# A change to a kernel

A Trainium2 kernel in Tile for eight cores. Each change is traced through the code before it is run; then its result is given, and at the end why.

## The inputs

From the reference program:

~~~python
kernel_name = 'mk_pixart_resid_d1_seqx_r2_48d257'
~~~

The reference program's inputs, by name, type and shape, before any split over the cores:

~~~text
x: bfloat16 [8, 512, 512]
ctx_1024: bfloat16 [8, 512, 512]
cond_1024: bfloat16 [8, 512]
L0_xcond_fusion_W: bfloat16 [512, 1024]
L0_xcond_fusion_b: bfloat16 [512]
L0_xcond_ln_gamma: bfloat16 [512]
L0_xcond_ln_beta: bfloat16 [512]
L0_ffn_W_fc: bfloat16 [2048, 512]
L0_ffn_ln_w: bfloat16 [2048]
L0_ffn_ln_b: bfloat16 [2048]
L0_ffn_W_proj: bfloat16 [512, 2048]
~~~

## The kernel

This version passes the check below. Lines that stand in the diff are not repeated here, as marked.

~~~python
import concourse.bass as bass
import concourse.tile as tile
from concourse import mybir
from concourse.masks import make_identity
AF = mybir.ActivationFunctionType
# ... lines 6 to 11 stand in the diff
        "x": (MESH, None, None),
        "L0_xcond_fusion_W": (MESH, None),
        "L0_xcond_fusion_b": (MESH,),
        "L0_ffn_W_fc": (MESH, None),
        "L0_ffn_W_proj": (None, MESH),
        "L0_ffn_ln_w": (MESH,),
        "L0_ffn_ln_b": (MESH,),
    }
def kernel(tc, ins, outs):
    nc = tc.nc
    out = outs[0]
    x, ctx, cond = ins["x"], ins["ctx_1024"], ins["cond_1024"]
    gam, bet = ins["L0_xcond_ln_gamma"], ins["L0_xcond_ln_beta"]
    GROUPS = [list(range(8))]
    pid = nc.sync.partition_id()
    with tc.sbuf_pool(name="cst", bufs=1) as cst, \
            tc.sbuf_pool(name="sm", bufs=4) as sm, \
            tc.psum_pool(name="pu", bufs=1) as pu:
        wk_cm = tc.sbuf_pool(name="wka", bufs=2)
        wk = wk_cm.__enter__()
        def ps_bf(tag="prep", bufs=1):
            return pu.tile([128, 1024], BF, name=tag, bufs=bufs)
        def ps_f(tag="prep", bufs=1):
            return pu.tile([128, 512], F32, name=tag, bufs=bufs)
        def ps_u(d):
            return ps_f("u%d" % d, 2)
        x_sb = cst.tile([128, 4, 512], BF, name="x_sb")
        xv = x[0].rearrange("(t p) d -> p t d", p=128)
        nc.scalar.dma_start(out=x_sb[:, 0:2, :], in_=xv[:, 0:2, :])
        nc.sync.dma_start(out=x_sb[:, 2:4, :], in_=xv[:, 2:4, :])
        ctx0 = wk.tile([128, 4, 512], BF, name="big0", bufs=1)
        nc.scalar.dma_start(out=ctx0[:], in_=ctx[0].rearrange("(t p) i -> p t i", p=128))
        lA = pid // 4 + 1
        rowu = (pid % 4) * 128
        wall = cst.tile([128, 2, 512], BF, name="wall")
        gcol = cst.tile([128, 4], BF, name="gcol")
        bcol_ = cst.tile([128, 4], BF, name="bcol")
        c0row = cst.tile([128, 512], BF, name="c0row")
        gb2 = cst.tile([128, 512], BF, name="gb2")
        nc.gpsimd.memset(c0row[:], 0.0)
        nc.gpsimd.memset(gb2[:], 0.0)
        cbc = cst.tile([128, 3], BF, name="cbc")
        wfu = cst.tile([64, 2, 512], BF, name="wfu")
        fc_mine = cst.tile([128, 2, 512], BF, name="fc_mine")
        pr_mine = cst.tile([128, 4, 256], BF, name="pr_mine")
        lnw = cst.tile([128, 2], BF, name="lnw")
        lnb = cst.tile([128, 2], BF, name="lnb")
        def ld(o, i):
# ... lines 60 to 74 stand in the diff
        ld(lnb[:], ins["L0_ffn_ln_b"].rearrange("(t p) -> p t", p=128))
        ident = cst.tile([128, 128], BF, name="ident")
        make_identity(nc, ident[:])
        identf = cst.tile([128, 128], F32, name="identf")
        ones = cst.tile([128, 512], BF, name="ones")
        nc.vector.memset(ones[:], 1.0)
        warm = sm.tile([128, 1], BF, name="warm", bufs=1)
        nc.scalar.activation(warm[:], ones[:, 0:1], AF.Sigmoid)
# ... lines 83 to 92 stand in the diff
        nc.vector.memset(inv2048[:], 1.0 / 2048)
        onesf = cst.tile([128, 128], F32, name="onesf")
        nc.gpsimd.memset(onesf[:], 1.0)
        mhalf = cst.tile([128, 8], F32, name="mhalf")
        nc.gpsimd.memset(mhalf[:], -0.5)
        dg = cst.tile([128, 4, 128], BF, name="dg")
        gf = cst.tile([128, 4], F32, name="gf")
        cT_m = cst.tile([128, 2, 4, 128], BF, name="cT_m")
        fu_m = cst.tile([128, 2, 4, 64], BF, name="fu_m")
        cTA = cst.tile([128, 8, 4, 128], BF, name="cTA")
        cTB = cst.tile([128, 8, 4, 128], BF, name="cTB")
        fusT = cst.tile([128, 8, 2, 4, 64], BF, name="fusT")
        brow_m = cst.tile([2, 320], BF, name="brow_m")
        brow = cst.tile([128, 8, 320], BF, name="brow")
        nc.gpsimd.memset(brow[:], 0.0)
        nbt = {}
        for i in range(8):
            nbt[i] = cst.tile([128, 256], BF, name="nbt%d" % i)
        fcT_m = cst.tile([128, 4, 256], BF, name="fcT_m")
        fcT = cst.tile([128, 8, 4, 256], BF, name="fcT")
        prT_m = cst.tile([128, 2, 512], BF, name="prT_m")
        prT = cst.tile([128, 8, 2, 512], BF, name="prT")
        asum_m = cst.tile([128, 2], F32, name="asum_m")
        asum = cst.tile([128, 8, 2], F32, name="asum")
        cc_m = cst.tile([128, 4, 2], F32, name="cc_m")
        ccg = cst.tile([128, 8, 4, 2], F32, name="ccg")
        with tc.collective(replica_groups=GROUPS, sems=8,
                           shared_outs=[cTA[:], cTB[:], fusT[:], brow[0:2], fcT[:], prT[:], asum[:], ccg[:]]) as cc:
            S = cc.sems
            def gather(dst, src, pat, sem):
                cc.remote_dma_broadcast_einops(dst, src, remote_sem=sem, repeat=pat)
                cc.wait_inc(sem, 16, acquire=[dst])
            def rstd_of(var, n):
                ve = sm.tile([128, 4], F32, name="ve")
                nc.vector.tensor_scalar(ve[:, 0:n], var, 1e-5, None, ALU.add)
# ... lines 128 to 155 stand in the diff
                    for k in range(4):
                        nc.tensor.transpose(p[:, k * 128:(k + 1) * 128], wall[:, u, k * 128:(k + 1) * 128], ident[:])
                else:
                    for i in range(2):
# ... lines 160 to 191 stand in the diff
                    o = i * 256
                    for k in range(4):
                        rhs = wT[:, u, o + k * n:o + (k + 1) * n].rearrange("p (o f) -> p o f", o=1).to_broadcast([128, 4, n])
                        nc.tensor.matmul(q[:, o:o + 4 * n], ng[:, k:k + 1].to_broadcast([128, 128]), rhs, start=(k == 0), stop=False)
                    for k in range(4):
# ... lines 197 to 209 stand in the diff
                p = ps_f()
                for u in range(2):
                    nc.tensor.matmul(p[0:2, u * 128:(u + 1) * 128], cb[:, u, :], ident[:], start=True, stop=False)
                    for k in range(4):
                        nc.tensor.matmul(p[0:2, u * 128:(u + 1) * 128], bt2[:, k, :], wT[:, u, k * 128:(k + 1) * 128], start=False, stop=(k == 3))
                nc.tensor.matmul(p[0:2, 256:320], cb[0:64, 2, :], ident[0:64, 0:64], start=True, stop=False)
                for i in range(8):
# ... lines 217 to 301 stand in the diff
                if l == 3:
                    return cTB[:, h, k, :]
                return cTA[:, (l - 1) * 4 + h, k, :]
            def bcol(l, h):
# ... lines 306 to 440 stand in the diff
            nc.scalar.activation(xn2[:], x2[:, t, :], AF.Identity, bias=nmr[:], scale=rs[:, 0:1])
            p = ps_bf("res%d" % (t % 2))
# ... lines 443 to 463 stand in the diff
                gg = g[:, s, hg * 4:hg * 4 + 4, :]
                for ip in range(2):
                    u = pu.tile([128, 2, 256], F32, name="u%d" % ip, bufs=2)
                    for i in range(2):
                        h = hg * 4 + ip * 2 + i
# ... lines 469 to 474 stand in the diff
                    sq = wk.tile([128, 4, 256], BF, name="sqg")
# ... lines 476 to 490 stand in the diff
                    st = ps_f()
                    for b in range(2):
                        for q, acc in enumerate((accg, accq)):
                            for k in range(4):
                                nc.tensor.matmul(st[:, q * 2 + b:q * 2 + b + 1], acc[:, k, b * 128:(b + 1) * 128], inv2048[:], start=(k == 0), stop=(k == 3))
                    nm = sm.tile([128, 2], F32, name="nm")
                    nc.vector.tensor_scalar(nm[:], st[:, 0:2], -1.0, None, ALU.mult)
                    m2 = sm.tile([128, 2], F32, name="m2b")
                    nc.vector.tensor_tensor(m2[:], nm[:], nm[:], ALU.mult)
                    ve = sm.tile([128, 2], F32, name="veb")
                    nc.vector.scalar_tensor_tensor(ve[:], st[:, 2:4], 1e-5, m2[:], ALU.add, ALU.subtract)
                    rr = sm.tile([128, 2], F32, name="rrb")
                    nc.gpsimd.tensor_tensor(rr[:], ve[:], mhalf[:, 0:2], ALU.pow)
                o = ps_u(t % 2)
                for h in range(16):
                    nc.tensor.matmul(o[:], g[:, s, h, tb * 128:(tb + 1) * 128], prT[:, h // 2, h % 2, :], start=(h == 0), stop=(h == 15))
                t1 = wk.tile([128, 512], F32, name="t1")
                nc.vector.scalar_tensor_tensor(t1[:], c12[:, 0, :], nm[:, tb:tb + 1], o[:], ALU.mult, ALU.add)
                nc.vector.scalar_tensor_tensor(om[:, t, :], t1[:], rr[:, tb:tb + 1], x2c[:, t, :], ALU.mult, ALU.add)
                cc.remote_dma_broadcast_einops(og[:, :, t, :], om[:, t, :], remote_sem=S[t], repeat="R p f -> S p R f")
                cc.wait_inc(S[t], 16, acquire=[og[:, :, t, :]])
                eng = nc.sync if t % 2 == 0 else nc.scalar
                eng.dma_start(out=out[:, t * 128:(t + 1) * 128, :].rearrange("b p d -> p b d"), in_=og[:, :, t, :])
        wk_cm.__exit__(None, None, None)
~~~

## The check

Each version is built for the chip and then run in the instruction-level simulator with its race detector on. The run must end, and the outputs must be finite and agree with the reference within bounds. A version can fail by a data race, a semaphore race, a deadlock, NaN or inf, wrong values, a read of memory that it has not written, or a refusal by the build. The simulator fills memory that was never written with NaN and refuses most reads of bytes that still belong to an earlier tile. Tile gives a tile its slot at its first write; tiles of one tag take their slots in the order in which the code first writes them, while other ready work may be reordered; a deadlock over slots is found when the kernel is built. The race detector takes semaphore waits and drains, with what follows from them, as order. Queue order serves between TensorE's matmuls and transposes, except in the row-tile case below; on another engine it does not order a compute instruction's write after an earlier compute instruction's read, whatever the distance. It also counts as data races, when nothing orders them, two engines on one PSUM bank and 32-partition quadrant, reads included; two matmuls from different row tiles of one tiling mode into one bank and quadrant; and two Pool instructions in which different Q7 cores both read or both write the same 16 partitions, the cores being counted from each operand's start partition. A wait on an engine's compute instruction covers its earlier compute instructions. Most reads of SBUF or PSUM bytes last written under another tensor's name are refused, padding included.

## Change 1, to the kernel above

~~~diff
--- before.py
+++ after.py
@@ -6,6 +6,7 @@
 ALU = mybir.AluOpType
 BF = mybir.dt.bfloat16
 F32 = mybir.dt.float32
+ET = mybir.EngineType
 MESH = ("core_a", "core_b", "hbm")
 def input_shard_spec():
     return {
@@ -60,15 +61,15 @@
             nc.sync.dma_start(out=o, in_=i)
         ld(wall[:, 0, :], ctx[bass.ds(lA, 1), bass.ds(rowu, 128), :].rearrange("l p i -> p (l i)"))
         ld(gcol[:], gam.rearrange("(t p) -> p t", p=128))
-        ld(bcol_[:], bet.rearrange("(t p) -> p t", p=128))
         ld(c0row[0:1, :], cond[0:1, :])
+        ld(fc_mine[:], ins["L0_ffn_W_fc"].rearrange("(t p) d -> p t d", p=128))
+        ld(pr_mine[:], ins["L0_ffn_W_proj"].rearrange("(t p) h -> p t h", p=128))
         ld(wall[:, 1, :], ctx[3, bass.ds(rowu, 128), :])
         ld(wfu[:], ins["L0_xcond_fusion_W"].rearrange("p (l i) -> p l i", l=2))
+        ld(bcol_[:], bet.rearrange("(t p) -> p t", p=128))
         ld(cbc[:, 0:1], cond[bass.ds(lA, 1), bass.ds(rowu, 128)].rearrange("l p -> p l"))
         ld(cbc[:, 1:2], cond[3:4, bass.ds(rowu, 128)].rearrange("l p -> p l"))
         ld(cbc[0:64, 2:3], ins["L0_xcond_fusion_b"].rearrange("(p o) -> p o", o=1))
-        ld(fc_mine[:], ins["L0_ffn_W_fc"].rearrange("(t p) d -> p t d", p=128))
-        ld(pr_mine[:], ins["L0_ffn_W_proj"].rearrange("(t p) h -> p t h", p=128))
         ld(gb2[0:1, :], gam.rearrange("(o h) -> o h", o=1))
         ld(gb2[1:2, :], bet.rearrange("(o h) -> o h", o=1))
         ld(lnw[:], ins["L0_ffn_ln_w"].rearrange("(t p) -> p t", p=128))
@@ -83,10 +84,9 @@
         wp = ps_f("res1")
         for _ in range(6):
             nc.tensor.matmul(wp[:], ones[:, 0:128], ones[:], start=True, stop=True)
-        for t in range(4):
-            nc.tensor.matmul(wp[:], ones[:, 0:128], x_sb[:, t, :], start=True, stop=True)
-        for t in range(4):
-            nc.tensor.matmul(wp[:], ones[:, 0:128], ctx0[:, t, :], start=True, stop=True)
+        def keep_warm(n):
+            for _ in range(n):
+                nc.tensor.matmul(wp[:], ones[:, 0:128], ones[:], start=True, stop=True)
         inv512 = cst.tile([128, 1], BF, name="inv512")
         nc.vector.memset(inv512[:], 1.0 / 512)
         inv2048 = cst.tile([128, 1], BF, name="inv2048")
@@ -128,28 +128,44 @@
                 rs = sm.tile([128, 4], F32, name="rs")
                 nc.gpsimd.tensor_tensor(rs[:, 0:n], ve[:, 0:n], mhalf[:, 0:n], ALU.pow)
                 return rs
-            order = tc.manual_schedule(engines={mybir.EngineType.DVE, mybir.EngineType.Activation})
+            order = tc.manual_schedule(engines={ET.DVE, ET.Activation, ET.PE, ET.Pool})
             order.__enter__()
+            idh = cst.tile([128, 128], BF, name="idh")
+            cb = cst.tile([128, 3, 2], BF, name="cb")
+            bt2 = cst.tile([128, 4, 2], BF, name="bt2")
+            ng = cst.tile([128, 4], BF, name="ng")
+            wT = wk.tile([128, 3, 512], BF, name="wT", bufs=1)
+            W0 = cst.tile([128, 4, 512], BF, name="W0")
+            c12 = cst.tile([128, 2, 512], F32, name="c12")
+            xb = cst.tile([128, 4, 512], BF, name="xb")
+            wb = cst.tile([128, 2, 2], BF, name="wb")
+            lnwf = cst.tile([128, 2], F32, name="lnwf")
+            th = cst.tile([128, 2], F32, name="th")
+            nth = cst.tile([128, 2], F32, name="nth")
             st6 = sm.tile([128, 4, 6], F32, name="bst")
             mv = sm.tile([128, 4, 2], F32, name="mv")
             xn = wk.tile([128, 4, 512], BF, name="big1", bufs=1)
-            for t in range(4):
+            xT = {}
+            def bn(t):
                 nc.vector.bn_stats(st6[:, t, :], x_sb[:, t, :])
                 nc.vector.bn_aggr(mv[:, t, :], st6[:, t, :])
-                if t == 1:
-                    rs01 = rstd_of(mv[:, 0:2, 1], 2)
-            for t in range(2):
-                nc.vector.tensor_scalar(xn[:, t, :], x_sb[:, t, :], mv[:, t, 0:1], rs01[:, t:t + 1], ALU.subtract, ALU.mult)
-            rs23 = rstd_of(mv[:, 2:4, 1], 2)
-            W0 = cst.tile([128, 4, 512], BF, name="W0")
-            for kp in range(2):
+            def xnorm(t, rs):
+                nc.vector.tensor_scalar(xn[:, t, :], x_sb[:, t, :], mv[:, t, 0:1], rs[:, t % 2:t % 2 + 1], ALU.subtract, ALU.mult)
+            def w0_T(kp):
                 p = ps_bf(("prep", "res0")[kp])
                 for i in range(2):
                     for t in range(4):
                         nc.tensor.transpose(p[:, i * 512 + t * 128:i * 512 + (t + 1) * 128],
                                             ctx0[:, t, (kp * 2 + i) * 128:(kp * 2 + i + 1) * 128], ident[:])
-                nc.scalar.copy(W0[:, kp * 2:kp * 2 + 2, :], p[:])
-            wT = wk.tile([128, 3, 512], BF, name="wT", bufs=1)
+                return p
+            def xT_T(c):
+                xT[c] = cst.tile([128, 4, 256], BF, name="xT%d" % c)
+                p = ps_bf("u0", 2)
+                for k in range(4):
+                    for t in range(2):
+                        o = k * 256 + t * 128
+                        nc.tensor.transpose(p[:, o:o + 128], xn[:, 2 * c + t, k * 128:(k + 1) * 128], ident[:])
+                return p
             def row_T(u):
                 p = ps_bf("u1", 2)
                 if u < 2:
@@ -160,32 +176,44 @@
                         for k in range(4):
                             o = (i * 4 + k) * 64
                             nc.tensor.transpose(p[:, o:o + 64], wfu[:, i, k * 128:(k + 1) * 128], ident[0:64, 0:64])
-                nc.scalar.copy(wT[:, u, :], p[:, 0:512])
-            row_T(0)
-            row_T(1)
-            xT = {}
-            for c in range(2):
-                if c == 1:
-                    for t in range(2, 4):
-                        nc.vector.tensor_scalar(xn[:, t, :], x_sb[:, t, :], mv[:, t, 0:1], rs23[:, t - 2:t - 1], ALU.subtract, ALU.mult)
-                xT[c] = cst.tile([128, 4, 256], BF, name="xT%d" % c)
-                p = ps_bf("u0", 2)
-                for k in range(4):
-                    for t in range(2):
-                        o = k * 256 + t * 128
-                        nc.tensor.transpose(p[:, o:o + 128], xn[:, 2 * c + t, k * 128:(k + 1) * 128], ident[:])
-                nc.vector.tensor_copy(xT[c][:, 0:2, :], p[:, 0:512])
-                nc.scalar.copy(xT[c][:, 2:4, :], p[:, 512:1024])
-            row_T(2)
-            order.__exit__(None, None, None)
+                return p
+            bn(0)
+            bn(1)
+            rs01 = rstd_of(mv[:, 0:2, 1], 2)
+            bn(2)
+            xnorm(0, rs01)
+            xnorm(1, rs01)
+            bn(3)
+            rs23 = rstd_of(mv[:, 2:4, 1], 2)
+            pA, pB = w0_T(0), w0_T(1)
+            nc.scalar.copy(W0[:, 0:2, :], pA[:])
+            nc.vector.tensor_copy(W0[:, 2:4, :], pB[:])
+            p = xT_T(0)
+            nc.vector.tensor_copy(xT[0][:, 0:2, :], p[:, 0:512])
+            nc.scalar.copy(xT[0][:, 2:4, :], p[:, 512:1024])
+            keep_warm(2)
+            xnorm(2, rs23)
+            xnorm(3, rs23)
+            p = row_T(0)
+            nc.scalar.copy(wT[:, 0, :], p[:, 0:512])
+            p = xT_T(1)
+            nc.vector.tensor_copy(xT[1][:, 0:2, :], p[:, 0:512])
+            nc.scalar.copy(xT[1][:, 2:4, :], p[:, 512:1024])
+            for k, w in enumerate((fc_mine, pr_mine)):
+                junk = wk.tile([128, 1024], BF, name="qpos", bufs=1)
+                nc.scalar.activation(junk[:], w[:], AF.Abs, accum_out=asum_m[:, k:k + 1])
+            gather(asum[:], asum_m[:], "R p f -> S p R f", S[4])
+            nc.vector.tensor_copy(gf[:], gcol[:])
+            for h in range(4):
+                nc.vector.tensor_scalar(dg[:, h, :], ident[:], gf[:, h:h + 1], None, ALU.mult)
+            nc.vector.tensor_scalar(ng[:], gcol[:], -1.0 / 512, None, ALU.mult)
+            nc.vector.tensor_copy(identf[:], ident[:])
+            nc.vector.tensor_scalar(idh[:], ident[:], 0.5, None, ALU.mult)
             for i in range(8):
                 nc.gpsimd.memset(nbt[i][:], 0.0)
-            cb = cst.tile([128, 3, 2], BF, name="cb")
-            bt2 = cst.tile([128, 4, 2], BF, name="bt2")
             nc.gpsimd.memset(cb[:], 0.0)
             nc.gpsimd.memset(bt2[:], 0.0)
-            ng = cst.tile([128, 4], BF, name="ng")
-            def prep_unit(u, dst):
+            def unit(u, dst):
                 q = ps_f("u1", 2)
                 n, parts = (128, 1) if u < 2 else (64, 2)
                 for i in range(parts):
@@ -197,13 +225,7 @@
                         sl = slice(o + k * n, o + (k + 1) * n)
                         nc.tensor.matmul(q[:, sl], dg[:, k, :], wT[:, u, sl], start=False, stop=(k == 3))
                 nc.scalar.copy(dst, q[:])
-            def prep_ctx():
-                nc.vector.tensor_copy(gf[:], gcol[:])
-                for h in range(4):
-                    nc.vector.tensor_scalar(dg[:, h, :], ident[:], gf[:, h:h + 1], None, ALU.mult)
-                nc.vector.tensor_scalar(ng[:], gcol[:], -1.0 / 512, None, ALU.mult)
-                prep_unit(0, cT_m[:, 0, :, :])
-                gather(cTA[:], cT_m[:, 0, :, :], "R p k f -> S p R k f", S[0])
+            def bias_rows():
                 nc.vector.tensor_copy(cb[:, 0:2, 0], cbc[:, 0:2])
                 nc.vector.tensor_copy(cb[0:64, 2, 0:1], cbc[0:64, 2:3])
                 nc.vector.tensor_copy(bt2[:, :, 1], bcol_[:])
@@ -217,85 +239,75 @@
                     nc.tensor.matmul(p[0:2, 256:320], bt2[:, i % 4, :], wT[:, 2, i * 64:(i + 1) * 64], start=False, stop=(i == 7))
                 nc.vector.tensor_copy(brow_m[:], p[0:2, 0:320])
                 gather(brow[0:2, :, :], brow_m[:], "R p f -> S p R f", S[3])
-            def prep_ctx2():
-                prep_unit(1, cT_m[:, 1, :, :])
-                gather(cTB[:], cT_m[:, 1, :, :], "R p k f -> S p R k f", S[1])
-                prep_unit(2, fu_m[:])
-                gather(fusT[:], fu_m[:], "R p l k f -> S p R l k f", S[2])
-            def prep_asum():
-                for k, w in enumerate((fc_mine, pr_mine)):
-                    junk = wk.tile([128, 1024], BF, name="qpos", bufs=1)
-                    nc.scalar.activation(junk[:], w[:], AF.Abs, accum_out=asum_m[:, k:k + 1])
-                gather(asum[:], asum_m[:], "R p f -> S p R f", S[4])
-            c12 = cst.tile([128, 2, 512], F32, name="c12")
-            xb = cst.tile([128, 4, 512], BF, name="xb")
-            def prep_ffn():
-                nc.vector.tensor_copy(identf[:], ident[:])
-                idh = cst.tile([128, 128], BF, name="idh")
-                nc.vector.tensor_scalar(idh[:], ident[:], 0.5, None, ALU.mult)
+            def thresholds():
                 as2 = sm.tile([128, 2], F32, name="as2")
                 nc.vector.tensor_reduce(as2[:], asum[:].rearrange("p r f -> p f r"), mybir.AxisListType.X, ALU.add)
                 thp = ps_f()
                 nc.tensor.matmul(thp[:, 0:2], onesf[:], as2[:], start=True, stop=True)
-                th = cst.tile([128, 2], F32, name="th")
-                nth = cst.tile([128, 2], F32, name="nth")
                 nc.vector.tensor_scalar(th[:], thp[:, 0:2], 0.5 / (2048 * 512), 0.5e-6, ALU.mult, ALU.add)
                 nc.vector.tensor_scalar(th[:], th[:], 1.0 + 2.0 ** -22, None, ALU.mult)
                 nc.vector.tensor_scalar(nth[:], th[:], -1.0, None, ALU.mult)
-                sg = {}
-                for w, src in enumerate((fc_mine, pr_mine)):
-                    for i, b in enumerate((nth, th)):
-                        if i == 0:
-                            sgt = wk.tile([128, 2, 1024], BF, name="big%d" % w, bufs=1)
-                        sg[w, i] = sgt[:, i, :]
-                        nc.scalar.activation(sg[w, i], src[:].rearrange("p a b -> p (a b)"), AF.Sign, bias=b[:, w:w + 1])
-                def sgn_T(p, po, w, o):
-                    for i in range(2):
-                        nc.tensor.matmul(p[:, po:po + 128], sg[w, i][:, o:o + 128], idh[:], start=(i == 0), stop=(i == 1))
-                for kp in range(2):
-                    p = ps_f()
-                    for k in range(2):
-                        for t in range(2):
-                            sgn_T(p, k * 256 + t * 128, 0, t * 512 + (kp * 2 + k) * 128)
-                    nc.scalar.copy(fcT_m[:, kp * 2:kp * 2 + 2, :], p[:])
-                gather(fcT[:], fcT_m[:], "R p k f -> S p R k f", S[5])
-                prQ = wk.tile([128, 2, 512], BF, name="prQ", bufs=1)
-                wb = cst.tile([128, 2, 2], BF, name="wb")
+            sg = {}
+            def signs(w, i):
+                if i == 0:
+                    sg[w] = wk.tile([128, 2, 1024], BF, name="big%d" % w, bufs=1)
+                src = (fc_mine, pr_mine)[w]
+                nc.scalar.activation(sg[w][:, i, :], src[:].rearrange("p a b -> p (a b)"), AF.Sign, bias=(nth, th)[i][:, w:w + 1])
+            def sgn_T(p, po, w, o):
+                for i in range(2):
+                    nc.tensor.matmul(p[:, po:po + 128], sg[w][:, i, o:o + 128], idh[:], start=(i == 0), stop=(i == 1))
+            def fc_T(kp):
+                p = ps_f()
+                for k in range(2):
+                    for t in range(2):
+                        sgn_T(p, k * 256 + t * 128, 0, t * 512 + (kp * 2 + k) * 128)
+                nc.scalar.copy(fcT_m[:, kp * 2:kp * 2 + 2, :], p[:])
+                if kp == 1:
+                    gather(fcT[:], fcT_m[:], "R p k f -> S p R k f", S[5])
+            def ln_cols():
                 nc.vector.tensor_copy(wb[:, :, 0], lnw[:])
                 nc.vector.tensor_copy(wb[:, :, 1], lnb[:])
-                lnwf = cst.tile([128, 2], F32, name="lnwf")
                 nc.vector.tensor_copy(lnwf[:], lnw[:])
-                for j in range(2):
-                    p = ps_f()
-                    for t in range(4):
-                        sgn_T(p, t * 128, 1, t * 256 + j * 128)
-                    nc.scalar.copy(prQ[:, j, :], p[:])
-                    nc.scalar.mul(prT_m[:, j, :], p[:], lnwf[:, j:j + 1])
-                gather(prT[:], prT_m[:], "R p j f -> S p R j f", S[6])
+            prQd = {}
+            def pr_T(j):
+                p = ps_f()
+                if j == 0:
+                    prQd[0] = wk.tile([128, 2, 512], BF, name="qpos", bufs=1)
+                prQ = prQd[0]
+                for t in range(4):
+                    sgn_T(p, t * 128, 1, t * 256 + j * 128)
+                nc.scalar.copy(prQ[:, j, :], p[:])
+                nc.scalar.mul(prT_m[:, j, :], p[:], lnwf[:, j:j + 1])
+                if j == 1:
+                    gather(prT[:], prT_m[:], "R p j f -> S p R j f", S[6])
+            def cc_cols():
                 ccp = ps_f()
+                prQ = prQd[0]
                 for dt in range(4):
                     for j in range(2):
                         nc.tensor.matmul(ccp[:, dt * 2:dt * 2 + 2], prQ[:, j, dt * 128:(dt + 1) * 128], wb[:, j, :], start=(j == 0), stop=(j == 1))
                 nc.vector.tensor_copy(cc_m[:], ccp[:, 0:8])
                 gather(ccg[:], cc_m[:], "R p j f -> S p R j f", S[7])
-            def prep_late():
-                ccs = sm.tile([128, 8], F32, name="ccs")
-                nc.vector.tensor_reduce(ccs[:], ccg[:].rearrange("p r j f -> p (j f) r"), mybir.AxisListType.X, ALU.add)
-                for q in range(2):
-                    bc = ps_f()
-                    for dt in range(4):
-                        nc.tensor.matmul(bc[:, dt * 128:(dt + 1) * 128], ccs[:, dt * 2 + q:dt * 2 + q + 1].to_broadcast([128, 128]), identf[:], start=True, stop=True)
-                    nc.scalar.copy(c12[:, q, :], bc[:])
-                fb = ps_f()
-                nc.tensor.matmul(fb[:], ones[:, 0:128], brow[:, :, 256:320], start=True, stop=True)
-                for t in range(4):
-                    nc.vector.tensor_tensor(xb[:, t, :], fb[:], x_sb[:, t, :], ALU.add)
+            ccs = cst.tile([128, 8], F32, name="ccs")
+            def c_row(q):
+                if q == 0:
+                    nc.vector.tensor_reduce(ccs[:], ccg[:].rearrange("p r j f -> p (j f) r"), mybir.AxisListType.X, ALU.add)
+                bc = ps_f()
+                for dt in range(4):
+                    nc.tensor.matmul(bc[:, dt * 128:(dt + 1) * 128], ccs[:, dt * 2 + q:dt * 2 + q + 1].to_broadcast([128, 128]), identf[:], start=True, stop=True)
+                nc.scalar.copy(c12[:, q, :], bc[:])
+            fbt = {}
+            def x_bias(t):
+                if t == 0:
+                    fbt[0] = ps_f()
+                    nc.tensor.matmul(fbt[0][:], ones[:, 0:128], brow[:, :, 256:320], start=True, stop=True)
+                nc.vector.tensor_tensor(xb[:, t, :], fbt[0][:], x_sb[:, t, :], ALU.add)
             inp = {(d, c): xT[c] for d in range(2) for c in range(2)}
             nbp = {}
             rfin, rsfin = {}, {}
-            carry = {}
             for d in range(2):
                 rsfin[d] = cst.tile([128, 4], F32, name="rsf%d" % d)
+            stt = pu.tile([128, 2, 256], F32, name="st", bufs=1)
             def wcol(l, k, h):
                 if l == 0:
                     return W0[:, k, h * 128:(h + 1) * 128]
@@ -306,135 +318,225 @@
                 if l == 3:
                     return brow[:, h, 128:256]
                 return brow[:, (l - 1) * 4 + h, 0:128]
-            def gates(l, d, c):
-                res = []
-                t_in = inp[d, c]
-                for hp in range(2):
-                    u = ps_u(d)
-                    for i in range(2):
-                        h = hp * 2 + i
-                        us = u[:, i * 256:(i + 1) * 256]
-                        for k in range(4):
-                            nc.tensor.matmul(us, wcol(l, k, h), t_in[:, k, :], start=(k == 0), stop=False)
-                        brw = c0row[:, h * 128:(h + 1) * 128] if l == 0 else bcol(l, h)
-                        nc.tensor.matmul(us, brw, ones[:, 0:256], start=False, stop=True)
+            steps = {}
+            class Step:
+                def __init__(self, i):
+                    self.i = i
+                    self.l, self.ci, self.d = i // 4, (i % 4) // 2, i % 2
+                    self.c = self.ci if self.d == 0 else 1 - self.ci
+                    self.own_gates = i < 2 or i >= 4
+                    self.gt = {} if self.own_gates else steps[3 - i].gt
+                    self.u, self.sc, self.sq = {}, {}, {}
+                def g_pe(self, hp, i):
+                    l, d, c = self.l, self.d, self.c
+                    if i == 0:
+                        self.u[hp] = ps_u(0 if l == 0 else d)
+                    h = hp * 2 + i
+                    us = self.u[hp][:, i * 256:(i + 1) * 256]
+                    brw = c0row[:, h * 128:(h + 1) * 128] if l == 0 else bcol(l, h)
+                    nc.tensor.matmul(us, brw, ones[:, 0:256], start=True, stop=False)
+                    for k in range(4):
+                        nc.tensor.matmul(us, wcol(l, k, h), inp[d, c][:, k, :], start=False, stop=(k == 3))
+                def g_act(self, hp):
+                    u = self.u[hp]
                     a_t = wk.tile([128, 512], F32, name="a_t", bufs=8)
                     b_t = wk.tile([128, 512], BF, name="b_t", bufs=8)
                     th_ = wk.tile([128, 512], BF, name="th_", bufs=3)
                     nc.scalar.activation(a_t[:], u[:], AF.Sigmoid, scale=-1.0)
                     nc.scalar.activation(th_[:], u[:], AF.Tanh)
+                    z = None
                     if hp == 0:
                         z = wk.tile([128, 512], BF, name="z")
                         nc.scalar.activation(z[:], u[:], AF.Sigmoid)
-                        nc.vector.tensor_scalar(a_t[:], a_t[:], 1e-8, None, ALU.max)
+                    self.gt[hp] = (a_t, b_t, th_, z)
+                def d_max(self, hp):
+                    a_t = self.gt[hp][0]
+                    nc.vector.tensor_scalar(a_t[:], a_t[:], 1e-8, None, ALU.max)
+                def d_mul(self, hp):
+                    a_t, b_t, th_, z = self.gt[hp]
+                    if hp == 0:
                         nc.vector.tensor_tensor(b_t[:], z[:], th_[:], ALU.mult)
-                        op1 = ALU.add
                     else:
                         nc.vector.scalar_tensor_tensor(b_t[:], a_t[:], 1.0, th_[:], ALU.subtract, ALU.mult)
-                        nc.vector.tensor_scalar(a_t[:], a_t[:], 1e-8, None, ALU.max)
-                        op1 = ALU.subtract
-                    res.append((a_t, b_t, op1))
-                return res
-            def scan(dst, d, a, b, op1, init):
-                if d == 0:
+                def scan(self, hp, i):
+                    l, d = self.l, self.d
+                    a_t, b_t = self.gt[hp][0:2]
+                    if hp == 0 and i == 0:
+                        pool = cst if l == 3 else wk
+                        self.r = pool.tile([128, 4, 256], BF, name="r%d%d%s" % (d, self.c, "f" if l == 3 else ""))
+                    if i == 0:
+                        self.sc[hp] = self.r[:, hp * 2:hp * 2 + 2, :] if l == 0 else wk.tile([128, 2, 256], BF, name="sc", bufs=6)
+                    last = 255 if d == 0 else 0
+                    init = 0.0 if self.ci == 0 else steps[self.i - 2].sc[hp][:, i, last:last + 1]
+                    op1 = ALU.add if hp == 0 else ALU.subtract
+                    dst, a, b = self.sc[hp][:, i, :], a_t[:, i * 256:(i + 1) * 256], b_t[:, i * 256:(i + 1) * 256]
+                    if d == 1:
+                        dst, a, b = dst[:, ::-1], a[:, ::-1], b[:, ::-1]
                     nc.vector.tensor_tensor_scan(dst, a, b, init, ALU.mult, op1)
-                else:
-                    nc.vector.tensor_tensor_scan(dst[:, ::-1], a[:, ::-1], b[:, ::-1], init, ALU.mult, op1)
-            def step(l, d, ci, gt=None):
-                c = ci if d == 0 else 1 - ci
-                last = 255 if d == 0 else 0
-                if gt is None:
-                    gt = gates(l, d, c)
-                pool = cst if l == 3 else wk
-                r = pool.tile([128, 4, 256], BF, name="r%d%d%s" % (d, c, "f" if l == 3 else ""))
-                st = stt[:, d, :]
-                scs = []
-                for hp in range(2):
-                    a_t, b_t, op1 = gt[hp]
-                    sc = r[:, hp * 2:hp * 2 + 2, :] if l == 0 else wk.tile([128, 2, 256], BF, name="sc", bufs=6)
+                def r_pe(self, hp):
+                    if self.l == 0:
+                        return
+                    d, c = self.d, self.c
+                    self.rp = ps_f("res%d" % d)
+                    nc.tensor.matmul(self.rp[:], ident[:], self.sc[hp][:].rearrange("p a b -> p (a b)"), start=True, stop=False)
                     for i in range(2):
+                        h = hp * 2 + i
                         sl = slice(i * 256, (i + 1) * 256)
-                        init = 0.0 if ci == 0 else carry[d, hp][:, i, last:last + 1]
-                        scan(sc[:, i, :], d, a_t[:, sl], b_t[:, sl], op1, init)
-                    scs.append(sc)
-                    if l > 0:
-                        rp = ps_f("res%d" % d)
-                        nc.tensor.matmul(rp[:], ident[:], sc[:].rearrange("p a b -> p (a b)"), start=True, stop=False)
-                        for i in range(2):
-                            h = hp * 2 + i
-                            sl = slice(i * 256, (i + 1) * 256)
-                            nc.tensor.matmul(rp[:, sl], dg[:, h, :], inp[d, c][:, h, :], start=False, stop=False)
-                            nc.tensor.matmul(rp[:, sl], gb2[:, h * 128:(h + 1) * 128], nbp[d, c][:], start=False, stop=(i == 1))
-                        nc.scalar.copy(r[:, hp * 2:hp * 2 + 2, :], rp[:])
-                    sq = wk.tile([128, 2, 256], BF, name="sq", bufs=6)
-                    nc.scalar.activation(sq[:], r[:, hp * 2:hp * 2 + 2, :], AF.Square)
-                    if hp == 0:
-                        sq0 = sq
-                for hp in range(2):
-                    carry[d, hp] = scs[hp]
-                for sb in range(2):
-                    bl = slice(sb * 128, (sb + 1) * 128)
-                    for k in range(4):
-                        nc.tensor.matmul(st[:, sb:sb + 1], r[:, k, bl], inv512[:], start=(k == 0), stop=(k == 3))
-                    for k in range(4):
-                        q = sq0 if k < 2 else sq
-                        nc.tensor.matmul(st[:, 2 + sb:3 + sb], q[:, k % 2, bl], inv512[:], start=(k == 0), stop=(k == 3))
-                ss = sm.tile([128, 4], F32, name="ss")
-                nc.vector.tensor_copy(ss[:], st[:, 0:4])
-                m2 = sm.tile([128, 2], F32, name="m2")
-                nc.vector.tensor_tensor(m2[:], ss[:, 0:2], ss[:, 0:2], ALU.mult)
-                ve = sm.tile([128, 2], F32, name="vs")
-                nc.vector.scalar_tensor_tensor(ve[:], ss[:, 2:4], 1e-5, m2[:], ALU.add, ALU.subtract)
-                if l == 3:
-                    nc.gpsimd.tensor_tensor(rsfin[d][:, 2 * c:2 * c + 2], ve[:], mhalf[:, 0:2], ALU.pow)
-                    rfin[d, c] = r
-                    return
-                AB = sm.tile([128, 2, 3], BF, name="AB")
-                nc.gpsimd.memset(AB[:, :, 2], 1.0)
-                nc.gpsimd.tensor_tensor(AB[:, :, 0], ve[:], mhalf[:, 0:2], ALU.pow)
-                nc.vector.scalar_tensor_tensor(AB[:, :, 1], ss[:, 0:2], -1.0, AB[:, :, 0], ALU.mult, ALU.mult)
-                for sb in range(2):
-                    nc.tensor.matmul(st[:, sb * 128:(sb + 1) * 128], AB[:, sb, 0:1].to_broadcast([128, 128]), ident[:], start=True, stop=True)
-                bcs = wk.tile([128, 1, 256], BF, name="bcs", bufs=4)
-                nc.scalar.copy(bcs[:, 0, :], st)
-                tt = wk.tile([128, 4, 256], BF, name="t%d%d" % (d, c))
-                nc.vector.tensor_tensor(tt[:], r[:], bcs[:].to_broadcast([128, 4, 256]), ALU.mult)
-                for sb in range(2):
-                    nc.tensor.matmul(st[0:2, sb * 128:(sb + 1) * 128], AB[:, sb, 1:3], ident[:], start=True, stop=True)
-                nb = nbt[(d * 2 + c) * 2 + l % 2]
-                nc.scalar.copy(nb[0:2, :], st[0:2, :])
-                inp[d, c], nbp[d, c] = tt, nb
-            stt = pu.tile([128, 2, 256], F32, name="st", bufs=1)
-            g0 = {0: gates(0, 0, 0)}
-            prep_ctx()
-            g0[1] = gates(0, 0, 1)
-            prep_ctx2()
-            prep_asum()
-            for l in range(4):
-                for ci in range(2):
-                    for d in range(2):
-                        step(l, d, ci, g0[ci if d == 0 else 1 - ci] if l == 0 else None)
-                if l == 0:
-                    prep_ffn()
-                if l == 2:
-                    prep_late()
+                        nc.tensor.matmul(self.rp[:, sl], dg[:, h, :], self.tin[:, h, :], start=False, stop=False)
+                        nc.tensor.matmul(self.rp[:, sl], gb2[:, h * 128:(h + 1) * 128], self.nbin[:], start=False, stop=(i == 1))
+                def r_act(self, hp):
+                    if self.l > 0:
+                        nc.scalar.copy(self.r[:, hp * 2:hp * 2 + 2, :], self.rp[:])
+                    self.sq[hp] = wk.tile([128, 2, 256], BF, name="sq", bufs=6)
+                    nc.scalar.activation(self.sq[hp][:], self.r[:, hp * 2:hp * 2 + 2, :], AF.Square)
+                def stats(self):
+                    st = stt[:, self.d, :]
+                    for sb in range(2):
+                        bl = slice(sb * 128, (sb + 1) * 128)
+                        for k in range(4):
+                            nc.tensor.matmul(st[:, sb:sb + 1], self.r[:, k, bl], inv512[:], start=(k == 0), stop=(k == 3))
+                        for k in range(4):
+                            nc.tensor.matmul(st[:, 2 + sb:3 + sb], self.sq[k // 2][:, k % 2, bl], inv512[:], start=(k == 0), stop=(k == 3))
+                def t_ss(self):
+                    self.ss = sm.tile([128, 4], F32, name="ss")
+                    nc.vector.tensor_copy(self.ss[:], stt[:, self.d, 0:4])
+                def t_m2(self):
+                    self.m2 = sm.tile([128, 2], F32, name="m2")
+                    nc.vector.tensor_tensor(self.m2[:], self.ss[:, 0:2], self.ss[:, 0:2], ALU.mult)
+                def t_ve(self):
+                    ve = sm.tile([128, 2], F32, name="vs")
+                    nc.vector.scalar_tensor_tensor(ve[:], self.ss[:, 2:4], 1e-5, self.m2[:], ALU.add, ALU.subtract)
+                    if self.l == 3:
+                        nc.gpsimd.tensor_tensor(rsfin[self.d][:, 2 * self.c:2 * self.c + 2], ve[:], mhalf[:, 0:2], ALU.pow)
+                        rfin[self.d, self.c] = self.r
+                        return
+                    self.AB = sm.tile([128, 2, 3], BF, name="AB")
+                    nc.gpsimd.memset(self.AB[:, :, 2], 1.0)
+                    nc.gpsimd.tensor_tensor(self.AB[:, :, 0], ve[:], mhalf[:, 0:2], ALU.pow)
+                def t_ab(self):
+                    nc.vector.scalar_tensor_tensor(self.AB[:, :, 1], self.ss[:, 0:2], -1.0, self.AB[:, :, 0], ALU.mult, ALU.mult)
+                def t_bc(self):
+                    for sb in range(2):
+                        nc.tensor.matmul(stt[:, self.d, sb * 128:(sb + 1) * 128], self.AB[:, sb, 0:1].to_broadcast([128, 128]), ident[:], start=True, stop=True)
+                def t_bcs(self):
+                    self.bcs = wk.tile([128, 1, 256], BF, name="bcs", bufs=4)
+                    nc.scalar.copy(self.bcs[:, 0, :], stt[:, self.d, :])
+                def t_t(self):
+                    tt = wk.tile([128, 4, 256], BF, name="t%d%d" % (self.d, self.c))
+                    nc.vector.tensor_tensor(tt[:], self.r[:], self.bcs[:].to_broadcast([128, 4, 256]), ALU.mult)
+                    inp[self.d, self.c] = tt
+                def t_nrow(self):
+                    for sb in range(2):
+                        nc.tensor.matmul(stt[0:2, self.d, sb * 128:(sb + 1) * 128], self.AB[:, sb, 1:3], ident[:], start=True, stop=True)
+                def t_nb(self):
+                    nb = nbt[(self.d * 2 + self.c) * 2 + self.l % 2]
+                    nc.scalar.copy(nb[0:2, :], stt[0:2, self.d, :])
+                    nbp[self.d, self.c] = nb
+            def get(i):
+                return steps.get(i)
+            extra = {
+                0: [lambda: unit(0, cT_m[:, 0, :, :]),
+                    lambda: gather(cTA[:], cT_m[:, 0, :, :], "R p k f -> S p R k f", S[0]),
+                    lambda: bias_rows()],
+                1: [lambda: unit(1, cT_m[:, 1, :, :]),
+                    lambda: gather(cTB[:], cT_m[:, 1, :, :], "R p k f -> S p R k f", S[1]),
+                    lambda: thresholds(), lambda: signs(0, 0), lambda: signs(0, 1)],
+                2: [lambda: fc_T(0), lambda: fc_T(1), lambda: ln_cols(), lambda: signs(1, 0), lambda: signs(1, 1)],
+                3: [lambda: unit(2, fu_m[:]),
+                    lambda: gather(fusT[:], fu_m[:], "R p l k f -> S p R l k f", S[2])],
+                4: [lambda: pr_T(0)],
+                5: [lambda: pr_T(1)],
+                6: [lambda: cc_cols()],
+                9: [lambda: c_row(0)],
+                10: [lambda: c_row(1)],
+                11: [lambda: x_bias(0)], 12: [lambda: x_bias(1)], 13: [lambda: x_bias(2)], 14: [lambda: x_bias(3)],
+            }
+            steps[0] = Step(0)
+            for hp in range(2):
+                for i in range(2):
+                    steps[0].g_pe(hp, i)
+                steps[0].g_act(hp)
+            for u in (1, 2):
+                p = row_T(u)
+                nc.scalar.copy(wT[:, u, :], p[:, 0:512])
+            for i in range(16):
+                A, B, C = steps[i], get(i - 1), get(i - 2)
+                if C is not None and C.l == 3:
+                    C = None
+                N = None
+                if i + 1 < 16:
+                    steps[i + 1] = Step(i + 1)
+                    N = steps[i + 1] if steps[i + 1].own_gates else None
+                    if steps[i + 1].l > 0:
+                        steps[i + 1].tin, steps[i + 1].nbin = inp[steps[i + 1].d, steps[i + 1].c], nbp[steps[i + 1].d, steps[i + 1].c]
+                if B:
+                    B.r_pe(1)
+                if A.own_gates:
+                    A.d_max(0)
+                    A.d_mul(0)
+                if N:
+                    N.g_pe(0, 0)
+                A.scan(0, 0)
+                if C:
+                    C.t_ab()
+                    C.t_bc()
+                if N:
+                    N.g_pe(0, 1)
+                A.scan(0, 1)
+                if B:
+                    B.r_act(1)
+                if C:
+                    C.t_bcs()
+                if B:
+                    B.stats()
+                A.r_pe(0)
+                if N:
+                    N.g_act(0)
+                if A.own_gates:
+                    A.d_mul(1)
+                if C:
+                    C.t_t()
+                if A.own_gates:
+                    A.d_max(1)
+                if B:
+                    B.t_ss()
+                A.scan(1, 0)
+                if B:
+                    B.t_m2()
+                A.scan(1, 1)
+                if B:
+                    B.t_ve()
+                if C:
+                    C.t_nrow()
+                    C.t_nb()
+                if N:
+                    N.g_pe(1, 0)
+                    N.g_pe(1, 1)
+                A.r_act(0)
+                if N:
+                    N.g_act(1)
+                for f in extra.get(i, ()):
+                    f()
         wk_cm.__exit__(None, None, None)
         wk_cm = tc.sbuf_pool(name="wkb", bufs=2, reuse_waits="tile")
         wk = wk_cm.__enter__()
         x2 = wk.tile([128, 4, 512], F32, name="x2", bufs=1)
         x2c = x2
         x2T = wk.tile([128, 4, 512], BF, name="x2T", bufs=1)
-        def fuse(d, t):
+        def fuse(d, t, first):
             f = ps_u(t % 2)
             for k in range(4):
                 nc.tensor.matmul(f[:], rfin[d, t // 2][:, k, (t % 2) * 128:(t % 2 + 1) * 128], fusT[:, :, d, k, :], start=(k == 0), stop=(k == 3))
-            nc.vector.scalar_tensor_tensor(x2[:, t, :], f[:], rsfin[d][:, t:t + 1], xb[:, t, :] if d == 0 else x2[:, t, :], ALU.mult, ALU.add)
-        for t in range(4):
-            fuse(0, t)
-        order = tc.manual_schedule(engines={mybir.EngineType.DVE})
-        order.__enter__()
-        pend = []
-        def norm(t, mv, rs):
+            nc.vector.scalar_tensor_tensor(x2[:, t, :], f[:], rsfin[d][:, t:t + 1], xb[:, t, :] if first else x2[:, t, :], ALU.mult, ALU.add)
+        nrm = {}
+        def bnx(t):
+            st6 = sm.tile([128, 6], F32, name="bst2")
+            mv = sm.tile([128, 2], F32, name="mv2")
+            nc.vector.bn_stats(st6[:], x2[:, t, :])
+            nc.vector.bn_aggr(mv[:], st6[:])
+            nrm[t] = (mv, rstd_of(mv[:, 1:2], 1))
+        def normT(t):
+            mv, rs = nrm[t]
             nmr = sm.tile([128, 1], F32, name="nmr")
             nc.vector.scalar_tensor_tensor(nmr[:], mv[:, 0:1], -1.0, rs[:, 0:1], ALU.mult, ALU.mult)
             xn2 = wk.tile([128, 512], BF, name="xn2")
@@ -443,21 +545,31 @@
             for k in range(4):
                 nc.tensor.transpose(p[:, k * 128:(k + 1) * 128], xn2[:, k * 128:(k + 1) * 128], ident[:])
             nc.scalar.copy(x2T[:, :, t * 128:(t + 1) * 128], p[:, 0:512])
-        for t in range(4):
-            fuse(1, t)
-            st6 = sm.tile([128, 6], F32, name="bst")
-            mv = sm.tile([128, 2], F32, name="mv")
-            nc.vector.bn_stats(st6[:], x2[:, t, :])
-            nc.vector.bn_aggr(mv[:], st6[:])
-            rs = rstd_of(mv[:, 1:2], 1)
-            pend.append((t, mv, rs))
-            if t > 0:
-                norm(*pend.pop(0))
-        norm(*pend.pop(0))
-        nc.scalar.activation(warm[:], rsfin[1][:, 0:1], AF.Gelu)
+        last = steps[15]
+        last.r_pe(1)
+        last.r_act(1)
+        fuse(1, 2, True)
+        fuse(1, 3, True)
+        last.stats()
+        last.t_ss()
+        fuse(0, 2, False)
+        last.t_m2()
+        bnx(2)
+        last.t_ve()
+        fuse(0, 3, False)
+        bnx(3)
+        nc.scalar.activation(warm[:], rsfin[1][:, 2:3], AF.Gelu)
+        normT(2)
+        fuse(0, 0, True)
+        normT(3)
+        fuse(0, 1, True)
+        fuse(1, 0, False)
+        bnx(0)
+        fuse(1, 1, False)
+        bnx(1)
         g = wk.tile([128, 2, 16, 256], BF, name="g", bufs=1)
         gst = {}
-        for s in range(2):
+        for s in (1, 0):
             accg = wk.tile([128, 4, 256], BF, name="accg")
             accq = wk.tile([128, 4, 256], BF, name="accq")
             for hg in range(4):
@@ -469,6 +581,8 @@
                         for k in range(4):
                             nc.tensor.matmul(u[:, i, :], fcT[:, h // 2, k, (h % 2) * 128:(h % 2 + 1) * 128], x2T[:, k, s * 256:(s + 1) * 256], start=(k == 0), stop=(k == 3))
                     nc.scalar.activation(gg[:, ip * 2:ip * 2 + 2, :], u[:], AF.Gelu)
+                if s == 1 and hg in (0, 1):
+                    normT(hg)
                 if hg == 0:
                     nc.scalar.activation(accq[:], gg, AF.Square)
                 else:
@@ -476,15 +590,16 @@
                     nc.scalar.activation(sq[:], gg, AF.Square)
                     nc.vector.tensor_tensor(accq[:], accq[:], sq[:], ALU.add)
                     nc.vector.tensor_tensor(accg[:], g[:, s, 0:4, :] if hg == 1 else accg[:], gg, ALU.add)
+                if s == 1:
+                    t = (2, 3, 0, 1)[hg]
+                    nc.vector.tensor_tensor(x2[:, t, :], x2[:, t, :], c12[:, 1, :], ALU.add)
             gst[s] = (accg, accq)
         order.__exit__(None, None, None)
-        for t in range(4):
-            nc.vector.tensor_tensor(x2c[:, t, :], x2[:, t, :], c12[:, 1, :], ALU.add)
         og = wk.tile([128, 8, 4, 512], BF, name="og", bufs=1)
         with tc.collective(replica_groups=GROUPS, sems=4, shared_outs=[og[:]]) as cc:
             S = cc.sems
             om = wk.tile([128, 4, 512], BF, name="om", bufs=1)
-            for t in range(4):
+            for n, t in enumerate((2, 3, 0, 1)):
                 s, tb = t // 2, t % 2
                 if tb == 0:
                     accg, accq = gst[s]
~~~

### Trace

1. Diff hunks, in order.
   - ET alias.
   - Loads reordered: `bcol_`, `fc_mine`, `pr_mine`.
   - Eight warm matmuls into `wp` (tag `res1`) replaced by `keep_warm`.
   - `manual_schedule` now names DVE, Activation, PE and Pool. It opens before the prologue and is exited only after the FFN loop. Several cst tiles are hoisted.
   - Prologue re-sequenced: `w0_T`, `xT_T`, `row_T`, and the `asum` gather on S[4] first.
   - Preparation is split into closures (`unit`, `bias_rows`, `thresholds`, `signs`, `fc_T`, `pr_T`, `cc_cols`, `c_row`, `x_bias`). `prQ` moves to tag `qpos`.
   - `step` becomes class `Step`, a 16-trip software pipeline over A=i, B=i-1, C=i-2, N=i+1.
   - The tail of step 15 is traced after `wk_cm.__exit__`. fuse/norm are reordered, `s in (1, 0)` is used, the `c12[:, 1, :]` add moves into the FFN loop, and the output order is 2, 3, 0, 1.

2. Loads and warm matmuls. Destinations and sources are unchanged. `wp` is last written in `keep_warm(2)`, before any later `res1` tile, and nothing reads it. Closed.

3. Prologue slots. `u0` has two buffers: xT_T(0) and xT_T(1), then step 0's two gate tiles. Each gate tile waits for the DVE/ACT copies out of an xT tile, and those are earlier on both queues. `u1` carries row_T(0), row_T(1), row_T(2), then `unit`, each copied by ACT at once. `prep`/`res0` hold pA/pB, copied by ACT and DVE. `W0[:, 2:4, :]` and `pB[:]` both hold 1024 elements, the shape pairing the xT copies use too. DVE may read bf16 PSUM. Closed.

4. Are the shared layer-0 gates right? Step 2 has d=0, ci=1, c=1 and takes `steps[1].gt`; step 1 has d=1, c=1. Step 3 has d=1, c=0 and takes `steps[0].gt`, c=0. Both directions read the same `xT[c]`. `own_gates` is false for 2 and 3, so `d_max`/`d_mul` run once per gate. For hp 1, `d_mul(1)` precedes `d_max(1)`, as the old code had it. Values hold.

5. Is N's input ready when captured? Step i+1 with l>0 needs the output of step i-3, whose `t_t` and `t_nb` run as C in trip i-1. In trip 3, step 4 takes `inp[0,0]` set in trip 2 by step 0. In trip 11, step 12 takes step 8's, set in trip 10. In trip 14, step 15 takes step 11's, set in trip 13, where C=11 still has l=2. C in trip i has the opposite direction from N, so `g_pe(1, ...)` still reads the same tile. `nbt` alternates on l % 2, and the old half is last read by r_pe(1) long before its rewrite. Closed.

6. Can the in-order queues wait on each other? PE in one trip: B.r_pe(1), N.g_pe(0,0), C.t_bc, N.g_pe(0,1), B.stats, A.r_pe(0), C.t_nrow, N.g_pe(1,*). ACT: B.r_act(1), C.t_bcs, N.g_act(0), C.t_nb, A.r_act(0), N.g_act(1). DVE: d_max/d_mul(0), scan(0,0), C.t_ab, scan(0,1), d_mul(1), C.t_t, d_max(1), B.t_ss, scan(1,0), t_m2, scan(1,1), t_ve.
   - C.t_bc needs t_ab, whose inputs come from the preceding trip.
   - A.r_pe(0) needs scan(0,1), which needs nothing later on PE.
   - B.t_ss needs stats, ahead of r_pe(0); t_nrow then waits for t_ss.
   - C.t_t needs t_bcs, before N.g_act(0) on ACT.
   Every edge points backwards in code order, so there is no cycle.

7. Ring counts.
   - `th_` has 3: at N.g_act(0), A holds two, one already consumed by d_mul(0); the third is free. N.g_act(1) follows d_mul(0).
   - `a_t` has 8: steps 0, 1, 4 and 5 fill eight; step 6's first (trip 5) needs a freed slot, and step 1's are last read by step 2, step 0's by step 3.
   - `sc` has 6, the tiles of three steps; step i's are last read as `init` by step i+2's scans or by r_pe.
   - `prep` holds `fbt` over trips 11 to 14, and no other `ps_f()` falls there; c_row(1) is in trip 10.
   - `qpos`: two junk tiles, then prQ from trip 4 to 6, both halves written by pr_T before `cc_cols`.
   - `big0`/`big1`: signs in trips 1 and 2, after the last transposes of ctx0 and xn.
   Closed.

8. PSUM bits and collisions. The Trainium skill's PSUM page says a starting matmul clears the bits of the whole bank over its quadrants. In g_pe, half 0 finishes with `stop=(k == 3)` before half 1 starts. In `stats` each column group ends before the next begins; t_bc and t_nrow are single matmuls. Data of the other `stt` half survives, since only bits are cleared. Both directions share the `stt` bank: t_bc (PE), t_bcs (ACT), stats (PE), t_ss (DVE), t_nrow (PE), t_nb (ACT). Same-bank accesses of two engines within a tensor are serialized by Tile, and the code order has no reader pair without a PE write between them. Closed.

9. Collectives. Each of S[0] to S[7] is used by one gather; only the order differs, equally on all cores. Gathers precede use: cTA trip 0 against trip 3, cTB trip 1 against trip 11, fusT trip 3, ccg trip 6 against trip 9. The second collective uses S[t] once per t. Within each collective no semaphore gets a second meaning.

10. Is the step-15 tail legal after `wk_cm.__exit__`? `last.r_pe(1)` reads `self.sc[1]` and `self.tin`, tiles of wka; `stats` reads the old `self.sq[0]`, while `sq[1]` comes from wkb. Could wkb overwrite them first? By tag order, wka holds big0 4 KiB, wT 3, big1 4, qpos 2, a_t 16, b_t 8, th_ 3, z 2, r00 4, then sq near 46 KiB. wkb holds x2 0 to 8, x2T to 12, sq to 18, xn2 to 20, g to 36, accg to 40, accq to 44. The early writes fall on dead tiles. The first tile over old sq is `sqg`, written after Gelu of matmuls that follow `stats` on PE. A release depends on all accessors of its tile, and wkb says `reuse_waits="tile"`, so the per-tile wait also has no cycle: the new sq does not wait on the old one in this layout. Whether the builder objects to a tile named after its pool closes is not in the printed lines.

11. Space. wka drops prQ (2 KiB): about 88 from 90. wkb gains sq (6 KiB): about 8+4+6+2+16+4+4+4+4+32+4 = 88, under the 90 that fitted before. cst and sm change by some hundred bytes. Fits.

12. Tail values. fuse(1,2) and (1,3) use step 13's result; fuse(0,2), (0,3) step 14's; fuse(0,0), (0,1) step 12's; fuse(1,0), (1,1) follow last.t_ve. `first` is True once per t: 2 and 3 with d=1, 0 and 1 with d=0. For s=1, x2T columns 256 to 512 come from normT(2), normT(3); normT(0), normT(1) run at hg 0 and 1, before s=0. The c12 add hits t=0 at hg=2, after normT(0) read x2, and t=1 at hg=3. Each t is added once. `gst[s]` is fetched at tb==0 for t=2 and t=0. Correct.

13. Weighing. No ordering, slot or value fault was found. The riskiest access is the read of wka tiles by `last.r_pe(1)` and `last.stats()` after the pool's exit. `reuse_waits="tile"`, with releases that follow all accessors, covers it. The remaining doubt is a builder refusal or slot cycle there. The forecast is a pass.

Verdict before the run: it passes the check (chance of passing: 71 in 100).

### Result

The version deadlocked.

~~~text
concourse.bass_interp.DeadlockException: Deadlock detected!
Core 0, ins I-1840, BassTilePoolBoundary (release boundary of pool wka) from kernel.py::520 deadlocked waiting for instruction I-1879, InstMatmult from kernel.py::399 to complete in instruction I-1840
Core 0, ins I-1840, BassTilePoolBoundary (release boundary of pool wka) from kernel.py::520 deadlocked waiting for instruction I-1880, InstMatmult from kernel.py::399 to complete in instruction I-1840
Core 0, ins I-1840, BassTilePoolBoundary (release boundary of pool wka) from kernel.py::520 deadlocked waiting for instruction I-2743, BassTileRelease from test.py::541 to start in instruction I-1840
Core 0, ins I-1841, BassTilePoolBoundary (alloc boundary of pool wkb) from kernel.py::522 deadlocked waiting for instruction I-1840, BassTilePoolBoundary (release boundary of pool wka) from kernel.py::520 to start in instruction I-1841
Core 0, ins I-1854, InstActivation from kernel.py::391 deadlocked waiting for instruction I-1841, BassTilePoolBoundary (alloc boundary of pool wkb) from kernel.py::522 to complete in instruction I-1854
Core 0, ins I-1860, InstTensorScalarPtr from kernel.py::530 deadlocked waiting for instruction I-1841, BassTilePoolBoundary (alloc boundary of pool wkb) from kernel.py::522 to complete in instruction I-1860
Core 0, ins I-1866, InstTensorScalarPtr from kernel.py::530 deadlocked waiting for instruction I-1841, BassTilePoolBoundary (alloc boundary of pool wkb) from kernel.py::522 to complete in instruction I-1866
Core 0, ins I-1866, InstTensorScalarPtr from kernel.py::530 deadlocked waiting for instruction I-1860, InstTensorScalarPtr from kernel.py::530 to start in instruction I-1866
Core 0, ins I-1873, InstMatmult from concourse/k
~~~

## Trying a fix

Step 10 of the trace named the doubtful place; its no-cycle claim is wrong. Line 391 fits the Square activation in `r_act`, and 399 the `sq` matmul in `stats`. I-1860 and I-1866 are the first two `fuse` results. Counting on, `stats` spans I-1867 to I-1882, so I-1879 and I-1880 are the second column's reads of `sq[0]`, a wka tile. On PE they follow reads of `sq[1]`, whose writer I-1854 takes its tile from wkb. I-1854 waits for alloc boundary I-1841, that for release boundary I-1840, and I-1840 for I-1879, I-1880 and release I-2743, likely that of `sq[0]`. `reuse_waits="tile"` does not remove this wait. The message is cut at its end. The repair must finish every wka access, `last.r_pe(1)` included, before the exit. Moving three calls does it and keeps the pipeline.

~~~diff
--- before.py
+++ after.py
@@ -518,4 +518,8 @@
                 for f in extra.get(i, ()):
                     f()
+        last = steps[15]
+        last.r_pe(1)
+        last.r_act(1)
+        last.stats()
         wk_cm.__exit__(None, None, None)
         wk_cm = tc.sbuf_pool(name="wkb", bufs=2, reuse_waits="tile")
@@ -546,10 +550,6 @@
                 nc.tensor.transpose(p[:, k * 128:(k + 1) * 128], xn2[:, k * 128:(k + 1) * 128], ident[:])
             nc.scalar.copy(x2T[:, :, t * 128:(t + 1) * 128], p[:, 0:512])
-        last = steps[15]
-        last.r_pe(1)
-        last.r_act(1)
         fuse(1, 2, True)
         fuse(1, 3, True)
-        last.stats()
         last.t_ss()
         fuse(0, 2, False)
~~~

`sq[1]` now comes from wka's six-buffer ring, where step 12's tile was last read in trip 13, so it waits for nothing later. The remaining tail uses sm, cst, PSUM and wkb only, and wkb loses the 6 KiB of `sq`. Step 15's result lies in cst. PE now runs `stats` before the two `fuse` calls, which need nothing in return. The risk is a second fault in the tail or output stage, which the deadlock kept from running. Chance of passing: 84 in 100.

The patched version passed the check.

The pass confirms that the cycle went through the wka reads left behind the exit; the patched version was not run on a chip. The patch cures the fault for the check by moving work, with no check loosened. It gives up having `fuse(1, 2, True)` and `fuse(1, 3, True)` ahead of `last.stats()` on PE. The try's sentence that every wka access must finish before the exit is stricter than the rule: a late access that waits for nothing of wkb closes no cycle. `last.r_pe(1)` had to move because `last.r_act(1)` copies the PSUM tile that it writes. A version with `last.stats()` left behind the exit was not run. No other printed place needs mending.

## Why change 1 failed

The case turns on a rule that the message gives: wkb's alloc boundary waits for the whole release boundary of wka, late readers included, even with `reuse_waits="tile"`. Before the change each `step` finished its wka accesses, both `sq` tiles among them, ahead of `wk_cm.__exit__`, so nothing the boundary waited for needed a tile of wkb.

On a chip. The build stops while the instructions are being ordered, so no program exists and nothing reaches a chip.

The trace in hindsight. Step 10 went wrong, and step 13 repeated it. Step 10 reached the right place and saw that "`sq[1]` comes from wkb", but took `reuse_waits="tile"` to mean that only overlapping tiles wait on each other, and spent its care on byte offsets. The wait is between pool boundaries, which no offset changes.

The printed code shows the dangerous shape: `stats` mixes a wka tile and a wkb tile, its sb=1 readers of `self.sq[0]` follow its sb=0 readers of `self.sq[1]`, and the PE order is fixed.

Step 6 said "Every edge points backwards in code order", but it walked only the 16 trips and left out the tail. The sums in step 11 recount to 88 KiB for each pool of the failing version; in the patched version wkb drops to 82 KiB, as its `sq` moves back to wka. The trace named no second fault, and the run of the patched version showed none.

To carry over. When a software pipeline's last stages move past a pool's exit, look for an instruction that still reads or writes the old pool's tiles but must wait, directly or through its queue or its inputs, for a tile of the next pool. The alloc boundary of a new pool that lies on the old pool's bytes waits for the old pool's release boundary, so such an access closes a cycle whatever the addresses of the tiles inside the two pools are.
